# A change to a kernel

A Trainium2 kernel in raw Bass. Each change is traced through the code before it is run; then its result is given, and at the end why.

## The inputs

From the reference program:

~~~python
kernel_name = 'mk_xattn_ffn_d1_seqx_r8_0f091e'
~~~

The reference program's inputs, by name, type and shape:

~~~text
x: float32 [2, 512, 128]
ctx_1024: float32 [2, 77, 128]
mask_Bx1xSxS2_ik1: int32 [2, 1, 512, 77]
L0_xattn_Wv: float32 [8, 8]
L0_xattn_Wk: float32 [8, 8]
L0_xattn_Wq: float32 [8, 8]
L0_xattn_Wo: float32 [128, 128]
L0_xattn_bo: float32 [128]
L0_ffn_router_w: float32 [8, 128]
L0_ffn_w_fc: float32 [8, 512, 128]
L0_ffn_w_proj: float32 [8, 128, 512]
L0_ffn_shared_fc: float32 [512, 128]
L0_ffn_shared_proj: float32 [128, 512]
~~~

## The kernel

This version passes the check below. Parts that the changes do not touch are left out, as marked.

~~~python
from contextlib import ExitStack
import concourse.bass as bass
from concourse import mybir
F32 = mybir.dt.float32
F32R = mybir.dt.float32r
BF16 = mybir.dt.bfloat16
I32 = mybir.dt.int32
U32 = mybir.dt.uint32
ALU = mybir.AluOpType
ACT = mybir.ActivationFunctionType
AX_X = mybir.AxisListType.X
P = 128
B, S, D = 2, 512, 128
NT = B * S // P
TB = S // P
H, HD = 16, 8
SK = 77
SKP = 80
UH = H // 2
JH = 4
NU = NT * 2
UPB = TB * 2
CH = UH * SKP // P
NE = 8
NN = NE + 1
# ... lines 26 to 32 stand in the diff
MASKED = -1e20
SCALE = 1.0 / float(D) ** 0.5
SMALL = 3 * HD
NDYN = (TOPK * S) // P - 1
TPH = NE + NDYN
NTILE = B * TPH
ROW = D + 4
ID, WT = D, D + 1
# ... lines 41 to 44 left out
HSLOTS = 8
# ... lines 46 to 50 left out
UPBANKS = 3
SENT_FIRST = 5
def xattn_moe(nc, x, ctx_t, mask, small, wo_r, bo, w_all, out):
    ctx = ExitStack()
    with ctx:
        def sb(name, shape, dt):
            return ctx.enter_context(nc.sbuf_tensor(name, shape, dt))
        def sem(name):
            return ctx.enter_context(nc.semaphore(name))
# ... lines 60 to 66 left out
        ctx_sb = sb("ctx_sb", [P, B * SK], F32)
# ... lines 68 to 72 left out
        ident_bf = sb("ident_bf", [P, P], BF16)
        head_mask = sb("head_mask", [P, H], F32)
        warm = sb("warm", [P, 512], BF16)
        minus_half = sb("minus_half", [P, TB], F32)
        stats = sb("stats", [P, 2, NT, 6], F32)
# ... lines 78 to 108 stand in the diff
        rows = sb("rows", [P, NT, TOPK, ROW], F32)
        empty = sb("empty", [P, ROW], F32)
# ... lines 111 to 115 left out
        before = sb("before", [P, NE, NE], F32)
# ... lines 117 to 144 left out
        hid = sb("hid", [P, HSLOTS, S], F32)
        upper_f = hid[:, 0, 0:P]
        ps = ctx.enter_context(nc.psum_tensor("ps", [P, 8, 512], F32))
        PROB_BANK = (4, 5)
        PV_BANK, MISC_BANK = 6, 7
        X_BANK = (6, 7, 4, 5)
        UP_BANK = (0, 1, 2)
        Y_BANK = (3, 4)
        XT_BANK = (5, 6)
        SHARED_BANK = (3, 5)
        x_in = [sem("x_in0"), sem("x_in1")]
        mask_in = [sem("mask_in0"), sem("mask_in1")]
        ctx_in, small_in, wo_in, bo_in = (sem(n) for n in ("ctx_in", "small_in", "wo_in", "bo_in"))
        w_in = [sem(f"w_in{n}") for n in range(NN)]
        extra_in = [sem(f"extra_in{j}") for j in range(NDYN)]
        xg_in = [sem(f"xg_in{g}") for g in range(NG)]
        y_in_done = [sem("y_in0"), sem("y_in1")]
        slots_set = [sem("slots_set0"), sem("slots_set1")]
        y_out = [sem("y_out0"), sem("y_out1")]
        slots_done = [sem("slots_done0"), sem("slots_done1")]
        out_done = sem("out_done")
        pool_step, dve_step = sem("pool_step"), sem("dve_step")
        ident_ready, const_ready, bd_ready, head_ready = (sem(n) for n in (
# ... lines 168 to 182 stand in the diff
            "logit_done", "gap_done", "gap_exp_done", "sel_done", "sel_sum_done"))
        rank_done, weight_done, copy_done, slot_done, net_done = (sem(n) for n in (
            "rank_done", "weight_done", "copy_done", "slot_done", "net_done"))
        up_done, relu_done, square_done, down_done = (sem(n) for n in (
            "up_done", "relu_done", "square_done", "down_done"))
        base_done, y_read, xgt_done, xgt_read, total_done = (sem(n) for n in (
            "base_done", "y_read", "xgt_done", "xgt_read", "total_done"))
        def at_least(eng, s, n):
            if n > 0:
# ... lines 192 to 204 stand in the diff
        def tiles_of(g):
            b, q = g // GPH, g % GPH
# ... lines 207 to 223 left out
        def load_y(eng, b, k):
            eng.wait_ge(y_out[b], 16 * TPH)
            rows_k = rows_of(y_dram[k * B * S:(k + 1) * B * S, :])
            eng.dma_start(y_in[b][:, k, :, :], rows_k[:, b, :, :]).then_inc(y_in_done[b], 16)
        block = ctx.enter_context(nc.Block())
        @block.sync
        def _(sp):
            x_v = rows_of(x)
            sp.dma_start(x_sb[:, 0:TB, :], x_v[:, 0, :, :]).then_inc(x_in[0], 16)
            sp.dma_start(ctx_sb[:, :], ctx_t).then_inc(ctx_in, 16)
            mask_v = rows_of(mask)
            for b in range(B):
                sp.dma_start(mask_sb[:, b * TB:(b + 1) * TB, :], mask_v[:, b, :, :]).then_inc(mask_in[b], 16)
            sp.dma_start(x_sb[:, TB:NT, :], x_v[:, 1, :, :]).then_inc(x_in[1], 16)
            sp.dma_start(wo_sb[:, :], wo_r).then_inc(wo_in, 16)
            sp.dma_start(bo_sb[:, :], bo.partition_broadcast(P)).then_inc(bo_in, 16)
            sp.wait_ge(empty_ready, 1)
            for n in range(NN):
                if n > 0:
                    sp.wait_ge(w_in[n - 1], 16)
                sp.dma_start(w[:, n, :], w_all[n, :, :]).then_inc(w_in[n], 16)
                if n in SET_AFTER:
                    b = SET_AFTER.index(n)
                    sp.dma_start(slots_dram.rearrange("(i p) c -> p i c", p=P)[:, b * TPH:(b + 1) * TPH, :],
                                 empty[:, :].unsqueeze(1).broadcast_to([P, TPH, ROW])).then_inc(slots_set[b], 16)
            slots_v = slots_dram.rearrange("(i p) c -> p i c", p=P)
            for b in range(B):
                sp.wait_ge(slots_done[b], 16 * TOPK * TB)
                for g in range(b * GPH, (b + 1) * GPH):
# ... lines 253 to 259 stand in the diff
                        sp.wait_ge(down_done, downs(block_of(i - TPH)))
                    if j >= 2:
                        sp.wait_ge(extra_in[j - 2], 16 * (b + 1))
                    n = sp.value_load(tile_net[0:1, b, j:j + 1], min_val=0, max_val=NE - 1)
# ... lines 264 to 268 left out
            sp.wait_ge(total_done, 1)
            sp.dma_start(out_v[:, 0, :, :], x2[:, 0:TB, :]).then_inc(out_done, 16)
            load_y(sp, 1, 0)
            sp.wait_ge(total_done, 2)
            sp.dma_start(out_v[:, 1, 0:TB // 2, :], x2[:, TB:TB + TB // 2, :]).then_inc(out_done, 16)
            sp.wait_ge(out_done, 16 * 3)
        @block.gpsimd
        def _(pool):
# ... lines 277 to 282 left out
            link(pool.affine_select(out=head_mask[:, :], in_=head_mask[:, :], compare_op=ALU.is_ge, fill=0.0,
                                    base=0, pattern=[[-HD, H]], channel_multiplier=1))
            pool.affine_select(out=head_mask[:, :], in_=head_mask[:, :], compare_op=ALU.is_ge, fill=0.0,
                               base=HD - 1, pattern=[[HD, H]], channel_multiplier=-1).then_inc(head_ready, 1)
            link(pool.memset(ident[:, :], 0.0))
# ... lines 288 to 293 stand in the diff
                                   minus_half[:, :], ALU.pow).then_inc(rstd_ready, 1)
            def mask_to_bias(first, last):
                pool.wait_ge(mask_in[first // TB], 16)
                pool.tensor_scalar(mask_bias[:, first:last, :], mask_sb[:, first:last, :],
                                   0.0, MASKED, ALU.is_equal, ALU.mult).then_inc(bias_ready, 1)
            pool.wait_ge(ident_ready, 1)
            pool.tensor_copy(ident_bf[:, :], ident[:, :]).then_inc(ident_ready, 1)
            pool.memset(empty[:, :], 0.0).then_inc(pool_step, 1)
            steps[0] += 1
            pool.wait_ge(pool_step, steps[0])
# ... lines 304 to 320 stand in the diff
                tiles = slice(b * TB, (b + 1) * TB)
                pool.tensor_tensor(x_bo[:, tiles, :], x_sb[:, tiles, :],
# ... lines 323 to 331 stand in the diff
                pool.iota(ints[:, 16:24], pattern=[[1, NE]], base=0, channel_multiplier=0)
                pool.iota(ints[:, 24:31], pattern=[[P, NE - 1]], base=P, channel_multiplier=0)
                pool.iota(ints[:, 32:40], pattern=[[-P, NE]], base=(NE - 1) * P, channel_multiplier=0)
                link(pool.iota(ints[:, 40:40 + NDYN], pattern=[[1, NDYN]], base=0, channel_multiplier=0))
                for k in range(TOPK):
                    pool.tensor_copy(rows[:, :, k, ID:ID + 1].rearrange("p t c -> p (t c)").bitcast(I32),
                                     ints[:, NT * k:NT * (k + 1)])
                pool.tensor_copy(iota_e[:, :], ints[:, 16:24])
                pool.tensor_copy(thresholds[:, :], ints[:, 24:31])
                pool.tensor_copy(k_extra[:, :], ints[:, 32:40])
                pool.tensor_copy(iota_tile[:, :], ints[:, 40:40 + NDYN])
                pool.memset(ones[:, :], 1.0)
                pool.memset(rows[:, :, :, WT + 1:ROW], 0.0)
                pool.memset(upper_f, 1.0)
                link(pool.memset(before[:, :, :], 1.0))
                pool.affine_select(out=before[:, :, :], in_=before[:, :, :], compare_op=ALU.is_ge, fill=0.0,
                                   base=-1, pattern=[[1, NE], [-1, NE]], channel_multiplier=0)
                link(pool.affine_select(out=upper_f, in_=upper_f, compare_op=ALU.is_ge, fill=0.0,
# ... lines 350 to 371 stand in the diff
                pool.wait_ge(copy_done, b + 1)
                pool.wait_ge(slot_done, b + 1)
                for i in range(first, last):
# ... lines 375 to 389 left out
        def _(act):
            act.dma_start(small_sb[:, :],
# ... lines 392 to 419 stand in the diff
                if b > 0:
                    act.wait_ge(pv_half, half + 1)
                at = 0
                for i, cnt in enumerate((3, CH - 3)):
                    act.wait_ge(pt_done, 2 * k + i + 1)
                    act.activation(prob_t[:, half, at:at + cnt, qt * P:(qt + 1) * P],
# ... lines 426 to 436 stand in the diff
            def copy_rows(b):
                tiles = slice(b * TB, (b + 1) * TB)
                act.wait_ge(xn_ready, TB * (B + b + 1))
                act.activation(rows[:, tiles, 1, 0:D], rows[:, tiles, 0, 0:D], ACT.Copy).then_inc(copy_done, 1)
            def gap_exps(b):
# ... lines 442 to 471 stand in the diff
                act.activation(r[:, u % RSLOTS, :], ps[:, UP_BANK[u % UPBANKS], :], ACT.Relu).then_inc(relu_done, 1)
            def read_group(g):
                i = tiles_of(g)
                act.wait_ge(xgt_done, g + 1)
                at = i[0] % TPH
                act.activation(xg_t[:, at:at + len(i), :],
                               ps[:, XT_BANK[g % 2], 0:len(i) * P].rearrange("p (i q) -> p i q", q=P),
                               ACT.Copy).then_inc(xgt_read, 1)
            def weigh(i):
                act.wait_ge(down_done, downs(block_of(i)))
                if i == YSLOTS:
                    act.wait_ge(y_out[0], 16 * TPH)
                act.activation(y_sb[:, i % YSLOTS, :], ps[:, Y_BANK[i % 2], 0:D], ACT.Copy,
                               scale=xg[:, i, WT:WT + 1]).then_inc(y_read, 1)
# ... lines 486 to 506 left out
        def _(dve):
# ... lines 508 to 514 left out
            def layer_norm_stats(which, src, g):
                for t in range(g * TB, (g + 1) * TB):
                    last = dve.bn_stats(stats[:, which, t, :], src[:, t, :])
                link(last)
                for t in range(g * TB, (g + 1) * TB):
                    last = dve.bn_aggr(mv[:, which, t, :], stats[:, which, t, :])
                link(last)
                dve.tensor_scalar(var_eps[:, which, g * TB:(g + 1) * TB], mv[:, which, g * TB:(g + 1) * TB, 1],
                                  EPS, None, ALU.add).then_inc(var_ready, 1)
            def layer_norm_apply(i, which, src, dst, g):
                dve.wait_ge(rstd_ready, i + 1)
                for t in range(g * TB, (g + 1) * TB):
                    dve.tensor_scalar(dst[:, t, :], src[:, t, :], mv[:, which, t, 0:1],
                                      rstd[:, which, t:t + 1], ALU.subtract, ALU.mult).then_inc(xn_ready, 1)
            dve.memset(warm[:, :], 0.0).then_inc(warm_ready, 1)
            dve.wait_ge(head_ready, 1)
            dve.wait_ge(small_in, 16)
            for i in range(3):
                dve.tensor_tensor(bd[:, i, :, :],
                                  small_sb[:, i * HD:(i + 1) * HD].unsqueeze(1).broadcast_to([P, H, HD]),
                                  head_mask[:, :].unsqueeze(2).broadcast_to([P, H, HD]),
# ... lines 536 to 550 stand in the diff
                                  ps[:, 2 * (k % 2):2 * (k % 2) + 2, 0:JH * SK]
                                  .rearrange("p g (j k) -> p g j k", k=SK), AX_X, ALU.max)\
                    .then_inc(max_done, 1)
            def scores_sub(k):
                dve.wait_ge(max_done, k + 1)
                at_least(dve, exp_done, k - 1)
                dve.tensor_tensor(s_sub[:, k % 2, :, :].rearrange("p (g j) k -> p g j k", j=JH),
                                  ps[:, 2 * (k % 2):2 * (k % 2) + 2, 0:JH * SK]
# ... lines 559 to 571 stand in the diff
                dve.tensor_tensor(x2[:, b * TB:(b + 1) * TB, :],
                                  ps[:, MISC_BANK, :].rearrange("p (t d) -> p t d", d=D),
                                  x_bo[:, b * TB:(b + 1) * TB, :], ALU.add).then_inc(x2_done, 1)
                dve.wait_ge(x2_done, b + 1)
            xn2 = rows[:, :, 0, 0:D]
            def route(b):
                dve.wait_ge(logit_done, b + 1)
                logits = ps[:, MISC_BANK, 0:TB * NE].rearrange("p (t e) -> p t e", e=NE)
                for t in range(TB):
                    last = dve.max(top[:, b, t, :], logits[:, t, :])
                link(last)
                for t in range(TB):
                    last = dve.max_index(top_at[:, b, t, :], top[:, b, t, :], logits[:, t, :])
# ... lines 585 to 591 left out
                dve.tensor_tensor(gap[:, b, :], top[:, b, :, 1], top[:, b, :, 0], ALU.subtract).then_inc(gap_done, 1)
                dve.wait_ge(sel_done, b + 1)
                with nc.allow_low_precision("counts of at most eight"):
                    dve.tensor_reduce(sel_sum[:, b, :], sel[:, b, :, :, :].rearrange("p k t e -> p e k t"),
                                      mybir.AxisListType.XY, ALU.add).then_inc(sel_sum_done, 1)
                step(dve.tensor_scalar(first_slot[:, b, :, :], top_at[:, b, :, 0:TOPK].rearrange("p t k -> p k t"),
                                       float(P), float(b * TPH * P), ALU.mult, ALU.add))
            def weigh(b):
                tiles = slice(b * TB, (b + 1) * TB)
                dve.wait_ge(gap_exp_done, b + 1)
                link(dve.tensor_scalar(w_den[:, b, :], gap_exp[:, b, :], 1.0, None, ALU.add))
                link(dve.reciprocal(rows[:, tiles, 0, WT], w_den[:, b, :]))
                dve.tensor_tensor(rows[:, tiles, 1, WT], gap_exp[:, b, :], rows[:, tiles, 0, WT], ALU.mult)\
                    .then_inc(weight_done, 1)
            def over_tiles(a):
                return a.unsqueeze(1).broadcast_to([P, TB, NE])
            def assign(b):
                dve.wait_ge(rank_done, b + 1)
                link(dve.tensor_tensor(over[:, :, :], count_ps().unsqueeze(2).broadcast_to([P, NE, NE - 1]),
                                       thresholds[:, :].unsqueeze(1).broadcast_to([P, NE, NE - 1]), ALU.is_gt))
                link(dve.tensor_reduce(extra[:, b, :], over[:, :, :], AX_X, ALU.add))
                link(dve.tensor_tensor(below[:, :, :], before[:, :, :],
                                       extra[:, b, :].unsqueeze(1).broadcast_to([P, NE, NE]), ALU.mult))
                link(dve.tensor_reduce(base_tile[:, b, :], below[:, :, :], AX_X, ALU.add))
                link(dve.scalar_tensor_tensor(shift0[:, :], base_tile[:, b, :], float(P), k_extra[:, :],
                                              ALU.mult, ALU.add))
                link(dve.scalar_tensor_tensor(moved[:, :, :], rank_ps(), float(P), over_tiles(shift0[:, :]),
                                              ALU.is_ge, ALU.mult))
                link(dve.tensor_tensor(slot_e[:, :, :], moved[:, :, :], rank_ps(), ALU.add))
                link(dve.tensor_tensor(slot_sel[:, :, :, :], sel[:, b, :, :, :],
                                       slot_e[:, :, :].unsqueeze(1).broadcast_to([P, TOPK, TB, NE]), ALU.mult))
                link(dve.tensor_reduce(slot_f[:, :, :], slot_sel[:, :, :, :], AX_X, ALU.add))
                dve.tensor_tensor(slot[:, b, :, :], slot_f[:, :, :], first_slot[:, b, :, :], ALU.add)\
                    .then_inc(slot_done, 1)
            def nets(b):
                link(dve.tensor_tensor(tile_end[:, :], base_tile[0:1, b, :], extra[0:1, b, :], ALU.add))
                link(dve.tensor_tensor(tile_cmp[:, :, :],
                                       tile_end[:, 0:NE - 1].unsqueeze(1).broadcast_to([1, NDYN, NE - 1]),
# ... lines 630 to 662 stand in the diff
                dve.wait_ge(relu_done, u + 1)
                if u >= HSLOTS:
                    dve.wait_ge(down_done, downs(u - HSLOTS))
                dve.tensor_tensor(hid[:, u % HSLOTS, :], r[:, u % RSLOTS, :], r[:, u % RSLOTS, :], ALU.mult)\
                    .then_inc(square_done, 1)
            def add_shared(b):
                tiles = slice(b * TB, (b + 1) * TB)
                dve.wait_ge(down_done, 1 if b == 0 else NTILE + 2)
                dve.tensor_tensor(x2[:, tiles, :], ps[:, SHARED_BANK[b], :].rearrange("p (t d) -> p t d", d=D),
                                  x2[:, tiles, :], ALU.add).then_inc(base_done, 1)
# ... lines 673 to 694 left out
            add_shared(1)
            add_terms(1, 0, TB // 2)
# ... lines 697 to 706 stand in the diff
                    pe.matmul(ps[:, 3, :], lhsT=warm[:, 0:P], rhs=warm[:, :], start=True, stop=True)
            keep_warm(WARM)
            pe.wait_ge(bd_ready, 3)
            pe.wait_ge(ctx_in, 16)
            def bd_of(i):
                return bd[:, i, :, :].rearrange("p h e -> p (h e)")
# ... lines 713 to 719 stand in the diff
                for t in range(TB):
                    pe.wait_ge(xn_ready, TB * i + t + 1)
                    pe.transpose(ps[:, bank, t * P:(t + 1) * P], src[:, g * TB + t, :], ident[:, :])\
                        .then_inc(done, 1)
            pe.wait_ge(ident_ready, 1)
# ... lines 725 to 733 stand in the diff
            pe.wait_ge(bias_ready, 1)
# ... lines 735 to 764 stand in the diff
                    i, at = (0, c) if c < 3 else (1, c - 3)
                    ins = pe.transpose(ps[:, PROB_BANK[i], at * P:(at + 1) * P],
                                       rows_n[:, c * P:(c + 1) * P], ident[:, :])
                    if c in (2, CH - 1):
                        ins.then_inc(pt_done, 1)
            def pv(b, c):
# ... lines 771 to 785 stand in the diff
                else:
                    pe.wait_ge(slot_done, b)
                for t in range(TB):
                    last = pe.matmul(ps[:, MISC_BANK, t * P:(t + 1) * P], lhsT=attn_t[:, t * P:(t + 1) * P],
                                     rhs=wo_sb[:, 0:D], start=True, stop=True)
                last.then_inc(proj_o, 1)
            xn2 = rows[:, :, 0, 0:D]
            def logits(b):
                pe.wait_ge(xn2_read, b + 1)
                for t in range(TB):
                    last = pe.matmul(ps[:, MISC_BANK, t * NE:(t + 1) * NE],
                                     lhsT=xn2_t[:, b, t * P:(t + 1) * P],
                                     rhs=wo_sb[:, D:D + NE], start=True, stop=True)
                last.then_inc(logit_done, 1)
            def ranks(b):
                pe.wait_ge(sel_done, b + 1)
                first = True
                for k in range(TOPK):
                    pe.matmul(rank_ps(), lhsT=upper[:, :], rhs=sel[:, b, k, :, :], start=first, stop=False)
                    first = False
                    for t in range(TB - 1):
                        pe.matmul(rank_ps()[:, t + 1:TB, :], lhsT=ones[:, :],
                                  rhs=sel[:, b, k, t, :].unsqueeze(1).broadcast_to([P, TB - 1 - t, NE]),
                                  start=False, stop=k == TOPK - 1 and t == TB - 2)
# ... lines 810 to 854 stand in the diff
                pe.wait_ge(xn2_read, b + 1)
                for f in range(FT):
                    u = first_shared(b) + f
                    if u == 0:
                        pe.wait_ge(sub_done, NU)
# ... lines 860 to 875 left out
            def transpose_group(g):
                pe.wait_ge(xg_in[g], 16)
                at_least(pe, xgt_read, g - 1)
# ... lines 879 to 885 stand in the diff
                last.then_inc(xgt_done, 1)
            def up(i):
# ... lines 888 to 897 left out
                for f in range(FT):
                    last = pe.matmul(ps[:, UP_BANK[u % UPBANKS], f * P:(f + 1) * P], lhsT=wt[:, f * P:(f + 1) * P],
                                     rhs=xg_t[:, j, :], start=True, stop=True)
                last.then_inc(up_done, 1)
            def down(i):
# ... lines 903 to 909 left out
                for f in range(FT):
                    last = pe.matmul(ps[:, Y_BANK[i % 2], 0:D], lhsT=hid[:, u % HSLOTS, f * P:(f + 1) * P],
# ... lines 912 to 962 left out
~~~

## The check

Each version is built for the chip and then run in the instruction-level simulator with its race detector on. The run must end, and the outputs must be finite and agree with the reference within bounds. A version can fail by a data race, a semaphore race, a deadlock, NaN or inf, wrong values, a read of memory that it has not written, or a refusal by the build. The simulator fills memory that was never written with NaN and refuses most reads of bytes that still belong to an earlier tile.

## Change 1, to the kernel above

~~~diff
--- before.py
+++ after.py
@@ -26,7 +26,10 @@
 FF = 512
 FT = FF // P
 TOPK = 2
-TLAG = 3
+TLAG = 2
+VT_AT = 2
+RG = P // JH
+HP = P // 2
 PNR = 4
 WARM = 9
 EPS = 1e-5
@@ -78,31 +81,27 @@
         mv = sb("mv", [P, 2, NT, 2], F32)
         var_eps = sb("var_eps", [P, 2, NT], F32)
         rstd = sb("rstd", [P, 2, NT], F32)
-        xn_hi = sb("xn_hi", [P, B, S], F32R)
-        xn_lo = sb("xn_lo", [P, B, S], F32R)
-        kblk_hi = sb("kblk_hi", [P, B, H, SK], F32R)
-        kblk_lo = sb("kblk_lo", [P, B, H, SK], F32R)
+        xn_t = sb("xn_t", [P, B, S], F32)
+        kblk = sb("kblk", [P, B, JH, SK], F32)
+        group_mask = sb("group_mask", [P, JH], F32)
+        half_mask = sb("half_mask", [P, UH], F32)
         bd = sb("bd", [P, 3, H, HD], F32)
         k_t = sb("k_t", [P, B * SK], F32)
-        v_t = sb("v_t", [P, B, SK], F32)
-        vblk_t = sb("vblk_t", [P, B, H, SKP], F32)
-        kq_hi = sb("kq_hi", [P, B, SK], F32R)
-        kq_lo = sb("kq_lo", [P, B, SK], F32R)
+        v_ones = sb("v_ones", [P, B, 2, SK], F32)
+        vblk_t = sb("vblk_t", [P, B, 2, UH, SKP], F32)
         mask_bias = sb("mask_bias", [P, NT, SK], BF16)
         v_area = sb("v_area", [P, XSLOTS * P], F32)
         vblk = v_area[:, 0:B * 2 * CH * P].rearrange("p (c q) -> p c q", q=P)
         xg_t = v_area[:, :].rearrange("p (i q) -> p i q", q=P)
         s_max = sb("s_max", [P, 2, UH], F32)
-        s_sum = sb("s_sum", [P, 2, UH], F32)
-        s_rec = sb("s_rec", [P, 2, UH], F32)
-        p_area = sb("p_area", [P, 4 * UH * SK + 2 * CH * S], F32)
+        p_area = sb("p_area", [P, NDYN * 2 * FF], F32)
         s_sub = p_area[:, 0:2 * UH * SK].rearrange("p (i h k) -> p i h k", i=2, h=UH)
-        prob = p_area[:, 2 * UH * SK:4 * UH * SK].rearrange("p (i h k) -> p i h k", i=2, h=UH)
-        prob_t = p_area[:, 4 * UH * SK:].rearrange("p (i c q) -> p i c q", i=2, c=CH)
-        w_spare = p_area[:, 0:NDYN * 2 * FF].rearrange("p (i c) -> p i c", c=2 * FF)
+        prob_t = p_area[:, 2 * UH * SK:2 * UH * SK + 2 * CH * S].rearrange("p (i c q) -> p i c q", i=2, c=CH)
+        w_spare = p_area[:, :].rearrange("p (i c) -> p i c", c=2 * FF)
         n_area = sb("n_area", [P, PNR * UH * SKP], F32)
         prob_n = n_area[:, :].rearrange("p (i h k) -> p i h k", i=PNR, h=UH)
         r = n_area[:, 0:RSLOTS * S].rearrange("p (i s) -> p i s", i=RSLOTS)
+        sum_rec = sb("sum_rec", [P, S], F32)
         attn_t = sb("attn_t", [P, S], F32)
         x2 = sb("x2", [P, NT, D], F32)
         xn2_t = sb("xn2_t", [P, B, S], F32)
@@ -168,15 +167,15 @@
             "ident_ready", "const_ready", "bd_ready", "head_ready"))
         bias_ready, xbo_ready, vblk_t_ready = sem("bias_ready"), sem("xbo_ready"), sem("vblk_t_ready")
         var_ready, rstd_ready, xn_ready = sem("var_ready"), sem("rstd_ready"), sem("xn_ready")
-        xt_done, xn_hi_done, xn_lo_done = sem("xt_done"), sem("xn_hi_done"), sem("xn_lo_done")
-        kv_done, kv_read, kq_done, kq_split, warm_ready = (sem(n) for n in (
-            "kv_done", "kv_read", "kq_done", "kq_split", "warm_ready"))
-        kblk_ready = [[sem(f"kblk_ready{b}{half}") for half in range(2)] for b in range(B)]
+        xt_done, xn_read = sem("xt_done"), sem("xn_read")
+        kv_done, k_read, v_read, kq_done, kblk_ready, warm_ready = (sem(n) for n in (
+            "kv_done", "k_read", "v_read", "kq_done", "kblk_ready", "warm_ready"))
+        ones_ready, hmask_ready = sem("ones_ready"), sem("hmask_ready")
         vt_done, vblk_ready = sem("vt_done"), sem("vblk_ready")
-        score_done, max_done, sub_done, exp_done, sum_done, rec_done, norm_done = (sem(n) for n in (
-            "score_done", "max_done", "sub_done", "exp_done", "sum_done", "rec_done", "norm_done"))
-        pt_done, pt_read, pv_half, attn_read, proj_o = (sem(n) for n in (
-            "pt_done", "pt_read", "pv_half", "attn_read", "proj_o"))
+        score_done, max_done, sub_done, exp_done = (sem(n) for n in (
+            "score_done", "max_done", "sub_done", "exp_done"))
+        pt_done, pt_read, pv_half, rec_done, attn_half, proj_o = (sem(n) for n in (
+            "pt_done", "pt_read", "pv_half", "rec_done", "attn_half", "proj_o"))
         x2_done, xt2_done, xn2_read = sem("x2_done"), sem("xt2_done"), sem("xn2_read")
         empty_ready, table_ready = sem("empty_ready"), sem("table_ready")
         logit_done, gap_done, gap_exp_done, sel_done, sel_sum_done = (sem(n) for n in (
@@ -192,13 +191,6 @@
                 eng.wait_ge(s, n)
         def heads_of(bank):
             return ps[:, bank, 0:JH * SK].rearrange("p (j k) -> p j k", k=SK)
-        def key_blocks(eng, dst, src, b, half):
-            heads = slice(half * UH, half * UH + UH)
-            eng.wait_ge(kq_split, 2)
-            eng.tensor_tensor(dst[:, b, heads, :],
-                              src[:, b, :].bitcast(F32).unsqueeze(1).broadcast_to([P, UH, SK]),
-                              head_mask[:, heads].unsqueeze(2).broadcast_to([P, UH, SK]), ALU.mult)\
-               .then_inc(kblk_ready[b][half], 1)
         def weights_of(i):
             j = i % TPH
             return w[:, 1 + j, :] if j < NE else w_spare[:, j - NE, :]
@@ -253,7 +245,7 @@
                     i = tiles_of(g)
                     sp.dma_start(xg[:, i[0]:i[-1] + 1, :], slots_v[:, i[0]:i[-1] + 1, :]).then_inc(xg_in[g], 16)
                 sp.wait_ge(net_done, b + 1)
-                sp.wait_ge(attn_read, B)
+                sp.wait_ge(attn_half, 2 * B)
                 for j in range(NDYN):
                     i = b * TPH + NE + j
                     if b > 0:
@@ -288,6 +280,7 @@
             pool.affine_select(out=ident[:, :], in_=ident[:, :], compare_op=ALU.not_equal, fill=1.0,
                                base=0, pattern=[[-1, P]], channel_multiplier=1).then_inc(ident_ready, 1)
             link(pool.memset(minus_half[:, :], -0.5))
+            pool.memset(v_ones[:, :, :, :], 1.0).then_inc(ones_ready, 1)
             def root_inverse(i, which, g):
                 pool.wait_ge(var_ready, i + 1)
                 pool.tensor_tensor(rstd[:, which, g * TB:(g + 1) * TB], var_eps[:, which, g * TB:(g + 1) * TB],
@@ -304,17 +297,10 @@
             pool.memset(empty[:, ID:ID + 1].bitcast(I32), SKIP).then_inc(empty_ready, 1)
             root_inverse(0, 0, 0)
             mask_to_bias(0, 1)
-            key_blocks(pool, kblk_lo, kq_lo, 0, 0)
             mask_to_bias(1, TB)
-            pool.memset(vblk_t[:, :, :, SK:SKP], 0.0).then_inc(const_ready, 1)
+            pool.memset(vblk_t[:, :, :, :, SK:SKP], 0.0).then_inc(const_ready, 1)
             pool.memset(prob_n[:, :, :, SK:SKP], 0.0).then_inc(const_ready, 1)
             root_inverse(1, 0, 1)
-            def normalise(k):
-                pool.wait_ge(rec_done, k + 1)
-                at_least(pool, pt_done, 2 * (k - PNR + 1))
-                pool.tensor_tensor(prob_n[:, k % PNR, :, 0:SK], prob[:, k % 2, :, :],
-                                   s_rec[:, k % 2, :].unsqueeze(2).broadcast_to([P, UH, SK]),
-                                   ALU.mult).then_inc(norm_done, 1)
             def add_bias(b):
                 pool.wait_ge(bo_in, 16)
                 pool.wait_ge(x_in[b], 16)
@@ -323,9 +309,11 @@
                                    bo_sb[:, :].unsqueeze(1).broadcast_to([P, TB, D]), ALU.add)\
                     .then_inc(xbo_ready, 1)
             def v_blocks(b):
-                pool.wait_ge(kv_read, 2)
-                pool.tensor_tensor(vblk_t[:, b, :, 0:SK], v_t[:, b, :].unsqueeze(1).broadcast_to([P, H, SK]),
-                                   head_mask[:, :].unsqueeze(2).broadcast_to([P, H, SK]),
+                pool.wait_ge(v_read, 2 * B)
+                pool.wait_ge(hmask_ready, 2)
+                pool.tensor_tensor(vblk_t[:, b, :, :, 0:SK],
+                                   v_ones[:, b, :, :].unsqueeze(2).broadcast_to([P, 2, UH, SK]),
+                                   half_mask[:, :].unsqueeze(1).unsqueeze(3).broadcast_to([P, 2, UH, SK]),
                                    ALU.mult).then_inc(vblk_t_ready, 1)
             def tables():
                 pool.iota(ints[:, 0:16], pattern=[[B * S, TOPK], [S, B], [1, TB]], base=0, channel_multiplier=TB)
@@ -350,22 +338,12 @@
                                         base=-1, pattern=[[1, P]], channel_multiplier=-1))
                 pool.tensor_copy(upper[:, :], upper_f).then_inc(table_ready, 1)
             v_blocks(0)
-            for k in range(NU):
-                if k == 14:
-                    root_inverse(2, 1, 0)
-                normalise(k)
-                if k == 4:
-                    mask_to_bias(TB, NT)
-                if k in (3, 8):
-                    key_blocks(pool, kblk_lo, kq_lo, 1, k // 8)
-                if k == 0:
-                    v_blocks(1)
-                if k == 6:
-                    tables()
-                if k == 9:
-                    add_bias(0)
-                if k == 12:
-                    add_bias(1)
+            v_blocks(1)
+            mask_to_bias(TB, NT)
+            tables()
+            add_bias(0)
+            add_bias(1)
+            root_inverse(2, 1, 0)
             def send_rows(b, first, last):
                 pool.wait_ge(slots_set[b], 16)
                 pool.wait_ge(weight_done, b + 1)
@@ -392,28 +370,16 @@
                           bass.AP(tensor=small.tensor, offset=0, ap=[[0, H], [SMALL, HD], [1, SMALL]]))\
                 .then_inc(small_in, 16)
             act.wait_ge(kv_done, 1)
-            act.activation(k_t[:, :], ps[:, PROB_BANK[0], 0:B * SK], ACT.Copy).then_inc(kv_read, 1)
-            act.activation(v_t[:, :, :].rearrange("p b k -> p (b k)"),
-                           ps[:, PROB_BANK[0], 256:256 + B * SK], ACT.Copy).then_inc(kv_read, 1)
-            act.wait_ge(kq_done, 1)
-            act.activation(kq_hi[:, :, :], ps[:, PROB_BANK[1], 0:B * SK].rearrange("p (b k) -> p b k", k=SK),
-                           ACT.Copy).then_inc(kq_split, 1)
+            act.activation(k_t[:, :], ps[:, PROB_BANK[0], 0:B * SK], ACT.Copy).then_inc(k_read, 1)
             for t in range(TB):
                 act.wait_ge(xt_done, t + 1)
-                act.activation(xn_hi[:, 0, t * P:(t + 1) * P], ps[:, X_BANK[t], 0:P], ACT.Copy)\
-                    .then_inc(xn_hi_done, 1)
-            def spread_keys(dst, src, b, half):
-                act.wait_ge(kq_split, 2)
-                for head in range(half * UH, half * UH + UH):
-                    last = act.activation(dst[:, b, head, :], src[:, b, :].bitcast(F32), ACT.Copy,
-                                          scale=head_mask[:, head:head + 1])
-                last.then_inc(kblk_ready[b][half], 1)
-            spread_keys(kblk_hi, kq_hi, 0, 1)
-            spread_keys(kblk_lo, kq_lo, 0, 1)
+                act.activation(xn_t[:, 0, t * P:(t + 1) * P], ps[:, X_BANK[t], 0:P], ACT.Copy).then_inc(xn_read, 1)
             def exps(k):
                 act.wait_ge(sub_done, k + 1)
-                at_least(act, norm_done, k - 1)
-                act.activation(prob[:, k % 2, :, :], s_sub[:, k % 2, :, :], ACT.Exp, scale=SCALE)\
+                at_least(act, pt_done, 2 * (k - PNR + 1))
+                if k == 0:
+                    act.wait_ge(const_ready, 2)
+                act.activation(prob_n[:, k % PNR, :, 0:SK], s_sub[:, k % 2, :, :], ACT.Exp, scale=SCALE)\
                     .then_inc(exp_done, 1)
             def read_transposed(k):
                 b, half, qt = k // UPB, k % UPB // TB, k % TB
@@ -426,11 +392,6 @@
                                    ps[:, PROB_BANK[i], 0:cnt * P].rearrange("p (c q) -> p c q", q=P),
                                    ACT.Copy).then_inc(pt_read, 1)
                     at += cnt
-            def read_attn(b):
-                act.wait_ge(pv_half, 2 * b + 2)
-                if b > 0:
-                    act.wait_ge(proj_o, b)
-                act.activation(attn_t[:, :], ps[:, PV_BANK, :], ACT.Copy).then_inc(attn_read, 1)
             def read_xn2(b):
                 act.wait_ge(xt2_done, TB * (b + 1))
                 act.activation(xn2_t[:, b, :], ps[:, MISC_BANK, :], ACT.Copy).then_inc(xn2_read, 1)
@@ -442,30 +403,25 @@
                 act.wait_ge(gap_done, b + 1)
                 act.activation(gap_exp[:, b, :], gap[:, b, :], ACT.Exp).then_inc(gap_exp_done, 1)
             for k in range(NU + TLAG):
-                if k == 16:
+                if k == 14:
                     read_xn2(0)
-                if k == 13:
-                    read_attn(0)
-                if k >= TLAG:
-                    read_transposed(k - TLAG)
-                if 4 <= k < 9:
-                    c = k - 4
+                if VT_AT <= k < VT_AT + 5:
+                    c = k - VT_AT
                     act.wait_ge(vt_done, c + 1)
                     act.activation(vblk[:, 4 * c:4 * c + 4, :],
                                    ps[:, MISC_BANK, :].rearrange("p (c q) -> p c q", q=P), ACT.Copy)\
                         .then_inc(vblk_ready, 1)
+                if k == 3:
+                    act.wait_ge(xt_done, NT)
+                    act.activation(xn_t[:, 1, :], ps[:, PV_BANK, :], ACT.Copy).then_inc(xn_read, 1)
                 if k < NU:
                     exps(k)
-                if k in (0, 1):
-                    spread_keys(kblk_hi, kq_hi, 1, k)
-                if k == 5:
-                    act.wait_ge(xt_done, NT)
-                    act.activation(xn_hi[:, 1, :], ps[:, PV_BANK, :], ACT.Copy).then_inc(xn_hi_done, 1)
-                if k == 16:
+                if k >= TLAG:
+                    read_transposed(k - TLAG)
+                if k == 14:
                     copy_rows(0)
-                if k == 17:
+                if k == 15:
                     gap_exps(0)
-            read_attn(1)
             def relu(u):
                 act.wait_ge(up_done, u + 1)
                 at_least(act, square_done, u - RSLOTS + 1)
@@ -536,15 +492,30 @@
                                   ALU.mult).then_inc(bd_ready, 1)
             dve.wait_ge(x_in[0], 16)
             layer_norm_stats(0, x_sb, 0)
+            dve.tensor_reduce(group_mask[:, :], head_mask[:, :].rearrange("p (g j) -> p j g", j=JH), AX_X, ALU.add)\
+                .then_inc(hmask_ready, 1)
+            dve.tensor_reduce(half_mask[:, :], head_mask[:, :].rearrange("p (i h) -> p h i", h=UH), AX_X, ALU.add)\
+                .then_inc(hmask_ready, 1)
+            def read_values(half):
+                rows_h = slice(half * HP, (half + 1) * HP)
+                dve.wait_ge(kv_done, 1)
+                dve.wait_ge(ones_ready, 1)
+                for b in range(B):
+                    at = 256 + b * SK
+                    dve.tensor_copy(v_ones[rows_h, b, half, :], ps[rows_h, PROB_BANK[0], at:at + SK])\
+                        .then_inc(v_read, 1)
+            def key_blocks(b):
+                dve.wait_ge(kq_done, 1)
+                dve.wait_ge(hmask_ready, 1)
+                dve.tensor_tensor(kblk[:, b, :, :],
+                                  ps[:, PROB_BANK[1], b * SK:(b + 1) * SK].unsqueeze(1).broadcast_to([P, JH, SK]),
+                                  group_mask[:, :].unsqueeze(2).broadcast_to([P, JH, SK]), ALU.mult)\
+                    .then_inc(kblk_ready, 1)
+            read_values(0)
+            read_values(1)
+            key_blocks(0)
             layer_norm_apply(0, 0, x_sb, xn, 0)
-            kq = ps[:, PROB_BANK[1], 0:B * SK].rearrange("p (b k) -> p b k", k=SK)
-            dve.wait_ge(kq_split, 1)
-            dve.tensor_tensor(kq_lo[:, :, :], kq, kq_hi[:, :, :].bitcast(F32), ALU.subtract).then_inc(kq_split, 1)
-            key_blocks(dve, kblk_hi, kq_hi, 0, 0)
-            for t in range(TB):
-                dve.wait_ge(xn_hi_done, t + 1)
-                dve.tensor_tensor(xn_lo[:, 0, t * P:(t + 1) * P], ps[:, X_BANK[t], 0:P],
-                                  xn_hi[:, 0, t * P:(t + 1) * P].bitcast(F32), ALU.subtract).then_inc(xn_lo_done, 1)
+            key_blocks(1)
             def scores_max(k):
                 dve.wait_ge(score_done, k + 1)
                 dve.tensor_reduce(s_max[:, k % 2, :].rearrange("p (g j) -> p g j", j=JH),
@@ -559,13 +530,14 @@
                                   .rearrange("p g (j k) -> p g j k", k=SK),
                                   s_max[:, k % 2, :].rearrange("p (g j) -> p g j", j=JH).unsqueeze(3)
                                   .broadcast_to([P, 2, JH, SK]), ALU.subtract).then_inc(sub_done, 1)
-            def probs_sum(k):
-                dve.wait_ge(exp_done, k + 1)
-                dve.tensor_reduce(s_sum[:, k % 2, :], prob[:, k % 2, :, :], AX_X, ALU.add).then_inc(sum_done, 1)
-            def probs_rec(k):
-                dve.wait_ge(sum_done, k + 1)
-                at_least(dve, norm_done, k - 1)
-                dve.reciprocal(s_rec[:, k % 2, :], s_sum[:, k % 2, :]).then_inc(rec_done, 1)
+            def attention_out(b, half):
+                own, other = slice(half * HP, (half + 1) * HP), slice((1 - half) * HP, (2 - half) * HP)
+                dve.wait_ge(pv_half, 2 * b + half + 1)
+                dve.reciprocal(sum_rec[own, :], ps[other, PV_BANK, :]).then_inc(rec_done, 1)
+                at_least(dve, proj_o, b)
+                dve.wait_ge(rec_done, 2 * b + half + 1)
+                dve.tensor_tensor(attn_t[own, :], ps[own, PV_BANK, :], sum_rec[own, :], ALU.mult)\
+                    .then_inc(attn_half, 1)
             def residual(b):
                 dve.wait_ge(proj_o, b + 1)
                 dve.wait_ge(xbo_ready, b + 1)
@@ -630,33 +602,31 @@
                                        iota_tile[0:1, :].unsqueeze(2).broadcast_to([1, NDYN, NE - 1]), ALU.is_le))
                 with nc.allow_low_precision("whole numbers below eight"):
                     dve.tensor_reduce(tile_net[:, b, 0:NDYN], tile_cmp[:, :, :], AX_X, ALU.add).then_inc(net_done, 1)
-            for k in range(NU + 1):
+            for k in range(NU):
                 if k == 0:
                     dve.wait_ge(x_in[1], 16)
                     layer_norm_stats(0, x_sb, 1)
-                if k < NU:
-                    scores_max(k)
-                if k > 0:
-                    probs_sum(k - 1)
-                if k < NU:
-                    scores_sub(k)
-                if k > 0:
-                    probs_rec(k - 1)
-                if k == 2:
+                scores_max(k)
+                scores_sub(k)
+                if k == 1:
                     layer_norm_apply(1, 0, x_sb, xn, 1)
-                if k == 6:
-                    dve.wait_ge(xn_hi_done, TB + 1)
-                    dve.tensor_tensor(xn_lo[:, 1, :], ps[:, PV_BANK, :], xn_hi[:, 1, :].bitcast(F32),
-                                      ALU.subtract).then_inc(xn_lo_done, 1)
-                if k == 14:
+                if k == 8:
+                    attention_out(0, 0)
+                if k == 10:
+                    attention_out(0, 1)
+                if k == 11:
                     residual(0)
                     layer_norm_stats(1, x2, 0)
+                if k == 12:
+                    layer_norm_apply(2, 1, x2, xn2, 0)
+                if k == 14:
+                    route(0)
                 if k == 15:
-                    layer_norm_apply(2, 1, x2, xn2, 0)
-            route(0)
-            weigh(0)
-            assign(0)
+                    weigh(0)
+                    assign(0)
             nets(0)
+            attention_out(1, 0)
+            attention_out(1, 1)
             residual(1)
             layer_norm_stats(1, x2, 1)
             def square(u):
@@ -697,10 +667,6 @@
             add_terms(1, TB // 2, TB)
         @block.tensor
         def _(pe):
-            def three(out_ap, w_h, w_l, m, m_l, start, stop):
-                pe.matmul(out_ap, lhsT=w_h, rhs=m, start=start, stop=False)
-                pe.matmul(out_ap, lhsT=w_h, rhs=m_l, start=False, stop=False)
-                return pe.matmul(out_ap, lhsT=w_l, rhs=m, start=False, stop=stop)
             pe.wait_ge(warm_ready, 1)
             def keep_warm(count):
                 for _ in range(count):
@@ -713,7 +679,7 @@
             pe.matmul(ps[:, PROB_BANK[0], 0:B * SK], lhsT=bd_of(0), rhs=ctx_sb[:, :], start=True, stop=True)
             pe.matmul(ps[:, PROB_BANK[0], 256:256 + B * SK], lhsT=bd_of(2), rhs=ctx_sb[:, :],
                       start=True, stop=True).then_inc(kv_done, 1)
-            pe.wait_ge(kv_read, 1)
+            pe.wait_ge(k_read, 1)
             pe.matmul(ps[:, PROB_BANK[1], 0:B * SK], lhsT=bd_of(1), rhs=k_t[:, :],
                       start=True, stop=True).then_inc(kq_done, 1)
             def transpose_x(i, src, g, bank, done):
@@ -725,9 +691,10 @@
             for t in range(TB):
                 pe.wait_ge(xn_ready, t + 1)
                 if X_BANK[t] == PROB_BANK[0]:
-                    pe.wait_ge(kv_read, 2)
+                    pe.wait_ge(k_read, 1)
+                    pe.wait_ge(v_read, 2 * B)
                 if X_BANK[t] == PROB_BANK[1]:
-                    pe.wait_ge(kq_split, 2)
+                    pe.wait_ge(kblk_ready, B)
                 pe.transpose(ps[:, X_BANK[t], 0:P], xn[:, t, :], ident[:, :]).then_inc(xt_done, 1)
                 keep_warm(1 if t < TB - 1 else 3)
             pe.wait_ge(ident_ready, 2)
@@ -735,30 +702,27 @@
             def scores(k):
                 b, half, qt = k // UPB, k % UPB // TB, k % TB
                 if k < TB:
-                    pe.wait_ge(xn_lo_done, k + 1)
-                if qt == 0:
-                    pe.wait_ge(kblk_ready[b][half], 2)
+                    pe.wait_ge(xn_read, k + 1)
+                if k == 0:
+                    pe.wait_ge(kblk_ready, 1)
                 if k == 1:
                     pe.wait_ge(bias_ready, 2)
                 if k == UPB:
                     pe.wait_ge(bias_ready, 3)
-                if k == UPB:
-                    pe.wait_ge(xn_lo_done, TB + 1)
+                    pe.wait_ge(xn_read, TB + 1)
                 at_least(pe, sub_done, k - 1)
                 for i in range(2):
-                    g = 2 * half + i
-                    dst = heads_of(2 * (k % 2) + i)
-                    q = slice(qt * P, (qt + 1) * P)
-                    pe.matmul(dst, lhsT=ident_bf[:, :],
+                    pe.matmul(heads_of(2 * (k % 2) + i), lhsT=ident_bf[:, :],
                               rhs=mask_bias[:, b * TB + qt, :].unsqueeze(1).broadcast_to([P, JH, SK]),
                               start=True, stop=False)
-                    heads = slice(g * JH, (g + 1) * JH)
-                    last = three(dst, xn_hi[:, b, q], xn_lo[:, b, q],
-                                 kblk_hi[:, b, heads, :], kblk_lo[:, b, heads, :], False, True)
+                q = slice(qt * P, (qt + 1) * P)
+                for i in range(2):
+                    dims = slice((2 * half + i) * RG, (2 * half + i + 1) * RG)
+                    last = pe.matmul(heads_of(2 * (k % 2) + i), lhsT=xn_t[dims, b, q], rhs=kblk[dims, b, :, :],
+                                     start=False, stop=True)
                 last.then_inc(score_done, 1)
             def transpose_probs(k):
-                pe.wait_ge(norm_done, k + 1)
-                pe.wait_ge(const_ready, 2)
+                pe.wait_ge(exp_done, k + 1)
                 at_least(pe, pt_read, 2 * k)
                 rows_n = prob_n[:, k % PNR, :, :].rearrange("p h k -> p (h k)")
                 for c in range(CH):
@@ -771,15 +735,14 @@
                 half = c // CH
                 if c % CH == 0:
                     pe.wait_ge(pt_read, 2 * (UPB * b + TB * (half + 1)))
-                    if b > 0 and c == 0:
-                        pe.wait_ge(attn_read, b)
+                    at_least(pe, attn_half, 2 * b + half)
                 pe.wait_ge(vblk_ready, (b * 2 * CH + c) // 4 + 1)
                 ins = pe.matmul(ps[:, PV_BANK, :], lhsT=vblk[:, b * 2 * CH + c, :],
-                                rhs=prob_t[:, half, c % CH, :], start=(c == 0), stop=(c == 2 * CH - 1))
+                                rhs=prob_t[:, half, c % CH, :], start=(c % CH == 0), stop=(c % CH == CH - 1))
                 if c % CH == CH - 1:
                     ins.then_inc(pv_half, 1)
             def project_out(b):
-                pe.wait_ge(attn_read, b + 1)
+                pe.wait_ge(attn_half, 2 * b + 2)
                 if b == 0:
                     pe.wait_ge(wo_in, 16)
                     pe.wait_ge(vblk_ready, 5)
@@ -810,45 +773,45 @@
                 pe.wait_ge(sel_sum_done, b + 1)
                 last = pe.matmul(count_ps(), lhsT=ones[:, :], rhs=sel_sum[:, b, :], start=True, stop=True)
                 last.then_inc(rank_done, 1)
-            pv_at = {7: (0, (0, 1)), 8: (0, (2, 3)), 9: (0, (4,)), 11: (0, (5, 6, 7)), 12: (0, (8, 9)),
-                     15: (1, (0,)), 16: (1, (1, 2)), 17: (1, (3, 4))}
+            pv_at = {6: (0, (0, 1)), 7: (0, (2, 3)), 8: (0, (4,)), 10: (0, (5, 6, 7, 8, 9)),
+                     14: (1, (0, 1)), 15: (1, (2, 3)), 16: (1, (4,))}
             for k in range(NU + TLAG):
                 if k < NU:
                     scores(k)
-                if k == 4:
+                if k == 2:
                     transpose_x(1, xn, 1, PV_BANK, xt_done)
-                if k >= TLAG:
-                    transpose_probs(k - TLAG)
-                if 4 <= k < 9:
-                    c0 = k - 4
+                if VT_AT <= k < VT_AT + 5:
+                    c0 = k - VT_AT
                     if c0 == 0:
-                        pe.wait_ge(xn_lo_done, TB)
+                        pe.wait_ge(xn_read, TB)
                         pe.wait_ge(vblk_t_ready, 1)
                     if c0 == 2:
                         pe.wait_ge(vblk_t_ready, 2)
                     at_least(pe, vblk_ready, c0)
                     pe.wait_ge(const_ready, 1)
-                    flat = vblk_t[:, :, :, :].rearrange("p b h k -> p (b h k)")
+                    flat = vblk_t[:, :, :, :, :].rearrange("p b i h k -> p (b i h k)")
                     for j in range(4):
                         c = 4 * c0 + j
                         last = pe.transpose(ps[:, MISC_BANK, j * P:(j + 1) * P], flat[:, c * P:(c + 1) * P],
                                             ident[:, :])
                     last.then_inc(vt_done, 1)
-                if k == 13:
-                    project_out(0)
                 if k in pv_at:
                     b, chunks = pv_at[k]
-                    if k == 7:
-                        pe.wait_ge(xn_lo_done, TB + 1)
+                    if k == 6:
+                        pe.wait_ge(xn_read, TB + 1)
                     for c in chunks:
                         pv(b, c)
-                if k == 15:
+                if k == 11:
+                    project_out(0)
+                if k == 13:
                     pe.wait_ge(x2_done, 1)
                     transpose_x(2, xn2, 0, MISC_BANK, xt2_done)
-                if k == 16:
+                if k == 14:
                     logits(0)
-                if k == 17:
+                if k == 15:
                     ranks(0)
+                if k >= TLAG:
+                    transpose_probs(k - TLAG)
             def first_shared(b):
                 return 0 if b == 0 else LAST_BLOCKS
             def up_shared(b):
@@ -879,7 +842,7 @@
                 if g == 0:
                     pe.wait_ge(pt_read, 2 * NU)
                 if g == 1:
-                    pe.wait_ge(attn_read, B)
+                    pe.wait_ge(attn_half, 2 * B)
                 for i in tiles_of(g):
                     last = pe.transpose(ps[:, XT_BANK[g % 2], i % TPH % GROUP * P:(i % TPH % GROUP + 1) * P], xg[:, i, 0:D],
                                         ident[:, :])
~~~

### Trace

1. Hunks in order.
- Constants: TLAG 3→2; VT_AT=2, RG=32, HP=64 are new.
- Buffers: hi/lo pairs become `xn_t`, `kblk`; `group_mask`, `half_mask`, `v_ones`, `sum_rec` are new; `prob`, `s_sum`, `s_rec` go; `p_area` is resized.
- Semaphores: `xn_read`, `k_read`, `v_read`, `kblk_ready`, `ones_ready`, `hmask_ready`, `attn_half`.
- SP: waits `attn_half` 4 before `w_spare`.
- Pool: `v_ones` memset, new `v_blocks`, no `normalise`, straight-line tail.
- ACT: `k_t`, `xn_t`, exps into `prob_n`; `read_attn` goes.
- DVE: masks, `read_values`, `key_blocks`, `attention_out`, new loop schedule.
- PE: scores with 32-row operands, PV per half, new `pv_at`, `transpose_probs` last.

2. Key algebra. `head_mask[p,h]` is 1 for h=p//8. The reduce with h=g*4+j gives `group_mask[p,j]`=1 where (p//8)%4==j. Score group 2*half+i takes dims 32g..32g+31, which hold exactly heads 4g..4g+3, so column block j is head 4g+j. For half=1, i=1 the slice is 96:128, a legal row start. Shapes are [32,128] and [32,4,77] into [128,4,77].

3. Value algebra. `half_mask[p,h]`=1 where (p//8)%8==h. For half 0, partitions 0..63 of `v_ones` hold V and 64..127 hold ones. PV therefore gives numerators on 0..63 and the sums of the matching heads 0..7 on 64..127. `reciprocal(sum_rec[own], ps[other])` pairs p with p+64, the same head modulo 8. Half 1 mirrors this. Both slices are 64 partitions starting at 0 or 64. The final multiply has one PSUM input and one SBUF input on equal partitions.

4. Padding. `vblk_t` and `prob_n` pads are zeroed under `const_ready`. PE waits 1 for the first; ACT waits 2 before exp 0, and PE waits on `exp_done`. Flattened, each half is 8*80=640=5 chunks, so chunk b*10+c matches `vblk`.

5. Who fills `v_ones`? Pool memset, then `ones_ready`, then four DVE copies (2 halves × B) raise `v_read` to 4. Pool waits `v_read, 2 * B`, and PE waits 4 before overwriting bank 4. `v_blocks` uses three free dims, as `slot_sel` does. Masks: `hmask_ready` 1 covers group_mask, because the first increment comes from the first reduce on a FIFO engine; Pool waits 2.

6. Start-up cycle? ACT k_t needs kv_done; PE kq needs k_read; DVE read_values needs kv_done and ones_ready; key_blocks(0) needs kq_done. DVE then applies norm 0, and PE's t=3 transpose into bank 5 waits kblk_ready 2, which follows. That wait also covers `kblk[:,1]` for unit 8. No cycle.

7. Could ACT and DVE collide on bank 4? ACT reads columns 0:154 after `kv_done`; DVE reads 256.. after `kv_done` and `ones_ready`. Nothing orders the two. The Trainium skill's PSUM page says two engines on one bank and quadrant at once collide, reads included. On silicon this is a hazard if they overlap. DVE comes here after layer-norm statistics, so overlap depends on timing. No bytes conflict. This stays open: it fails only if the check counts read against read.

8. PE row tiles: for unit 0, masks go to banks 0 and 1, then rows 0..31 to bank 0 and rows 32..63 to bank 1. The two narrow tiles use different banks. Bank 0 is reused at k=2 after `sub_done` 1. The mask matmul has start=True over the same 308 columns, and the narrow ones accumulate.

9. Loop, early trips. PE k=2: scores(2) needs sub_done 1; transpose_x(1) needs xn_ready 5..8 from DVE k=1; bank 6 was read, since scores(0) waited xn_read 1. VT waits xn_read 4 and vblk_t_ready 1, freeing bank 7 and, for transpose_probs(0), banks 4 and 5. ACT k=2 reads VT 0, does exps(2), then read_transposed(0), all matching PE order. ACT k=3 needs vt_done 2 from PE k=3 and xt_done 8. Good.

10. Slots. exps(5) waits pt_done 4, which is units 0 and 1 transposed; it overwrites slot 1, unit 1. `s_sub` reuse waits exp_done k-1. Good.

11. Middle trips. PE k=6 pv(0,0) needs pt_read 8: unit 3 was transposed at PE k=5 and read at ACT k=5. PE k=8 finishes half 0, pv_half 1; DVE k=8 takes it, attn_half 1. PE k=10 c=5 needs pt_read 16 (unit 7, k=9) and attn_half 1. DVE k=10 gives 2. ACT read_transposed(8) needs pv_half 1 and unit 12 needs 2; both are earlier. PE k=11 projects; DVE k=11 residual follows. Pool root_inverse(2) needs only var_ready 3, and feeds DVE k=12. PE k=13 waits xn_ready 12 from there.

12. Late trips. PE k=14: pv(1,0) needs pt_read 24 (unit 11, ACT k=13) and attn_half 2; logits needs xn2_read, first at ACT k=14. DVE k=14 route needs logit_done after sub(14). PE k=15 ranks needs sel_done and sel_sum_done, both from route. ACT k=15: exps(15), read unit 13 (PE k=15 end), gap_exps; after sub(15), DVE weigh(0) waits on gap_exps and assign(0) on PE's ranks. No cycle. Is rank_ps in a score bank? Its line is left out, but project_out(1) writing bank 7 waits slot_done 1, which fits bank 7.

13. Tail. attention_out(1,0) needs pv_half 3 from PE k=16. `attn_t` reuse waits proj_o 1. pv(1,5) would need attn_half 3, which DVE gives; its call is left out. The chunks issued inside the loop are b=1, 0..4, as before. Relu writes `r` over `prob_n` after up_done, which follows all transposes in PE order.

14. Aliases. `p_area` is 7168 elements; s_sub plus prob_t take 1232+5120=6352. SP waits attn_half 4, behind the last PV and every exp. Group 1 writes bank 6 after attn_half 4. Total SBUF shrinks.

15. Weighing. Algebra, counts and waits close. The riskiest new access is the PSUM bank 6 sharing between PV and DVE, closed by `at_least(pe, attn_half, 2 * b + half)`. The residual doubt is the unordered read pair on bank 4 in step 7, possible rather than certain. A pass is expected.

Verdict before the run: it passes the check (chance of passing: 75 in 100).

### Result

The version failed with a data race.

~~~text
PsumBankConflict: PSUM bank conflict (core 0): DVE READ(ps) and the earlier Activation READ(ps) both use PSUM bank 4, partitions 0-31, and nothing orders them: the earlier instruction is Activation instruction #2 and engine DVE is only synchronized with Activation instructions through #0.
Prior Instruction I-598 : ACT Activation wait:S[kv_done]>=1 out=[dt.float32@k_t_set:[[154, 128], [1, 154]]] in=[dt.float32@ps_set+2048:[[4096, 128], [1, 154]], 0, 1, 0] func=ActivationFunctionType.Copy  update:S[k_read]++1
Current Instruction I-963 : DVE TensorCopy wait:S[ones_ready]>=1 out=[dt.float32@v_ones_set:[[308, 64], [1, 77]]] in=[dt.float32@ps_set+2304:[[4096, 64], [1, 77]]]  update:S[v_read]++1
~~~

## Trying a fix

Step 7 of the trace found this fault. The ACT copy into `k_t` (I-598) and the DVE copy into `v_ones` (I-963) read PSUM bank 4 on partitions 0-31, at byte offsets 2048 and 2304. `read_values` needs a wait on `k_read`.

~~~diff
--- before.py
+++ after.py
@@ -500,4 +500,5 @@
                 rows_h = slice(half * HP, (half + 1) * HP)
                 dve.wait_ge(kv_done, 1)
+                dve.wait_ge(k_read, 1)
                 dve.wait_ge(ones_ready, 1)
                 for b in range(B):
~~~

`k_read` rises when the ACT copy completes, so all four DVE copies from bank 4 now follow it. ACT needs only `kv_done` there, and that rests on work DVE has already issued, so no cycle forms. No count or space changes. Later ACT reads of banks 4 and 5 follow PE waits on `v_read` and `kblk_ready`. The remaining risk is a second fault in the new loop order, the 32-row matmuls or a left-out line. Chance of passing: 80 in 100.

The patched version passed the check.

The run confirms that waiting on `k_read` removes the conflict and that no other fault stops this check; the patched version was not run on a chip. The patch cures the fault and gives up only the possible overlap of the ACT copy with the DVE copies. The cause's "at byte offsets 2048 and 2304" is false: these count F32 elements, since bank 4 starts at 4 × 512 = 2048.

## Why change 1 failed

The rule is in the Trainium skill's PSUM page: two engines may not use one bank and quadrant at once, reads against reads included. Before the change both reads were on ACT, whose queue kept them apart.

The chip is exposed too: the page measured ScalarE-read with VectorE-read raising `PSUM_COLLISION`, with mostly wrong data. Whether these two reads overlap in time there was not measured.

The trace in hindsight. Step 7 found the exact pair and the missing order, then left it: "it fails only if the check counts read against read". That was left undecided although the PSUM page it cited includes reads against reads, and the check runs with a race detector on. "No bytes conflict" does not help, since the rule goes by bank and quadrant, not address. "Overlap depends on timing" does not help either: a shared `kv_done` releases both engines and orders neither after the other.

Step 15 then ranked this as "possible rather than certain" and forecast a pass. An unordered pair is enough for the race detector, whatever the timing. It also named bank 6 as the riskiest access, though that sharing has the wait `at_least(pe, attn_half, 2 * b + half)`, while nothing ordered the two readers of bank 4.

The counts rechecked in steps 10, 11, 12 and 14 hold: `pt_done` 4, `pt_read` 16 and 24, and 6352 of 7168 elements.

To carry over. When a change moves one of several PSUM reads from ScalarE to VectorE, list every access to that bank and quadrant and demand an order between the two engines' accesses, by a direct wait or through a chain of waits, even for two reads of disjoint columns. A shared wait on the producing matmul orders neither reader against the other.
